# A change to a kernel

A Trainium2 kernel in Tile for eight cores. Each change is traced through the code before it is run; then its result is given, and at the end why.

## The inputs

From the reference program:

~~~python
kernel_name = 'mk_decoder_postln_d1_seqx_r2_754a04'
~~~

The reference program's inputs, by name, type and shape, before any split over the cores:

~~~text
x: bfloat16 [4, 2048, 512]
ctx_1024: bfloat16 [4, 154, 512]
fside_1x16xSxS2_0: bfloat16 [1, 16, 2048, 154]
L0_attn_Wq: bfloat16 [512, 512]
L0_attn_Wk: bfloat16 [512, 512]
L0_attn_fc1_w: bfloat16 [16, 1]
L0_attn_fc1_b: bfloat16 [16]
L0_attn_fc2_w: bfloat16 [512, 16]
L0_attn_fc2_b: bfloat16 [512]
L0_xattn_w_out: bfloat16 [512, 512]
L0_ffn_W_in: bfloat16 [512, 2048]
L0_ffn_b_in: bfloat16 [2048]
L0_ffn_W_out: bfloat16 [2048, 512]
L0_ffn_b_out: bfloat16 [512]
~~~

## The kernel

This version passes the check below.

~~~python
import math
import ml_dtypes
import numpy as np
import concourse.bass as bass
from concourse import mybir
from concourse.libnrt import (
    PhysicalAddress,
    get_dma_mask_from_physical,
    logical_to_physical_core_id,
)
ENG = mybir.EngineType
BF = mybir.dt.bfloat16
F32 = mybir.dt.float32
I16 = mybir.dt.int16
ACTF = mybir.ActivationFunctionType
ALU = mybir.AluOpType
AX = mybir.AxisListType
PSUM = bass.MemoryType.PSUM
D = 512
NT = 8
NK = 154
HD = 32
GW = 4 * NK
VW = 4 * (HD + 1)
GP = 640
FF = 2048
WCOLS = 2056
QMAX = 32767.0
EPS = 1e-5
SQRT_FMAX = float(np.float32(1.8446742e19))
ALL = [list(range(8))]
def input_shard_spec():
    eight = ("core_a", "core_b", "hbm")
    return {
        "x": (("core_a", "core_b"), None, None),
        "ctx_1024": (("core_a", "core_b"), None, None),
        "L0_ffn_W_in": (None, eight),
        "L0_ffn_W_out": (eight, None),
    }
def _tables():
    bf = ml_dtypes.bfloat16
    inv = np.float32(32.0) ** (-np.arange(0, D, 2, dtype=np.float32) / np.float32(D))
    ang = np.arange(2048, dtype=np.float32)[:, None] * inv[None, :].astype(np.float32)
    trig = np.stack([np.cos(ang.astype(np.float64)), np.sin(ang.astype(np.float64))])
    trig = trig.reshape(2, 2, 4, 2, 128, 2, 128)
    trig = trig.transpose(3, 6, 1, 0, 5, 2, 4).reshape(2, 128, 2, 2, 2, 512)
    low = np.arange(128)[None, :] <= np.arange(128)[:, None]
    causal = np.where(low, 0.0, -1e30)
    other = np.zeros((2, 128, 128), np.float32)
    other[0] = -1e30
    vinit = np.zeros((128, 4, 5, VW), np.float32)
    for pos in range(GW):
        vinit[pos % 128, :, pos // 128, (pos // NK) * 33 + 32] = 1.0
    consts = np.stack([np.eye(128), causal], axis=1)
    return trig.astype(bf), consts.astype(bf), other.astype(bf), vinit.astype(bf)
def _rank_address(arm, r):
    phys = logical_to_physical_core_id(
        arm.logical - arm.logical % 8 + r, arm.node_id_4, trn_type="TRN2"
    )
    return PhysicalAddress.from_phys(phys, node_id=arm.node_id_4)
def _send(cc, arm, r, dst, src, sem):
    to = _rank_address(arm, r)
    mask = get_dma_mask_from_physical(arm.pa.phys, to.phys)
    cc.remote_dma(
        dst, src, remote_sem=sem, pid=to.pnc, routing_id=to.rid, dma_engine_mask=mask
    )
    return bin(mask).count("1")
def _arrivals(arm, r, ranks):
    to = _rank_address(arm, r).phys
    return sum(
        bin(get_dma_mask_from_physical(_rank_address(arm, k).phys, to)).count("1") for k in ranks
    )
def kernel(tc, ins, outs):
    nc = tc.nc
    x_in = ins["x"]
    ctx_in = ins["ctx_1024"]
    fs = ins["fside_1x16xSxS2_0"]
    out = outs[0]
    trig_np, consts_np, other_np, vinit_np = _tables()
    trig_d = nc.inline_tensor(trig_np, name="trig_tab")
    consts_d = nc.inline_tensor(consts_np, name="consts_tab")
    other_d = nc.inline_tensor(other_np, name="other_tab")
    vinit_d = nc.inline_tensor(vinit_np, name="vinit_tab")
    eye32_d = nc.inline_tensor(np.eye(128, dtype=np.float32), name="eye32_tab")
    pid = nc.sync.partition_id()
    h = nc.sync.snap(pid % 2)
    const = tc.alloc_tile_pool(name="const", bufs=1)
    small = tc.alloc_tile_pool(name="small", bufs=6)
    consts = const.tile([128, 2, 128], BF, name="consts")
    ident, causal = consts[:, 0], consts[:, 1]
    other = const.tile([128, 128], BF, name="other")
    ident32 = const.tile([128, 128], F32, name="ident32")
    f1b = const.tile([128, 48], F32, name="f1b")
    f1bf = const.tile([128, 48], BF, name="f1bf")
    b1 = const.tile([48, 1], F32, name="b1")
    b1bf = const.tile([48, 1], BF, name="b1bf")
    fc2T = const.tile([48, D], BF, name="fc2T")
    Kbd = const.tile([128, 4, GW], BF, name="Kbd")
    Vblk = const.tile([128, 4, 5, VW], BF, name="Vblk")
    wout = const.tile([128, 4, D], BF, name="wout")
    wg = const.tile([128, 8, WCOLS], BF, name="wg")
    x_own = const.tile([128, NT, D], BF, name="x_own")
    binb = const.tile([128, 16], F32, name="binb")
    binbf = const.tile([128, 16], BF, name="binbf")
    boutr = const.tile([1, D], BF, name="boutr")
    ones1 = const.tile([1, 128], BF, name="ones1")
    ones32 = const.tile([1, 128], F32, name="ones32")
    mhalf = const.tile([128, 1], F32, name="mhalf")
    oparts = const.tile([128, NT, 2], F32, name="oparts")
    ocol = const.tile([128, NT], F32, name="ocol")
    rsc = const.tile([128, 3, NT], F32, name="rsc")
    hT = const.tile([48, 1024], BF, name="hT")
    amx = const.tile([128, NT], F32, name="amx")
    wam = const.tile([128, 4], F32, name="wam")
    wsc = const.tile([128, 4], F32, name="wsc")
    wq_n = const.tile([128, 2, 4, D], BF, name="slot_a")
    xT = const.tile([128, 4, 1024], BF, name="slot_b")
    warm = const.tile([128, 128], BF, name="warm")
    xs1 = tc.alloc_tile_pool(name="xs1", bufs=1)
    x1 = xs1.tile([128, NT, D], BF, name="x1")
    x1T = xs1.tile([128, NT, 4, 128], BF, name="x1T")
    s2 = tc.alloc_tile_pool(name="s2", bufs=2)
    biasp = tc.alloc_tile_pool(name="biasp", bufs=3)
    s1 = tc.alloc_tile_pool(name="s1", bufs=1)
    s1w = tc.alloc_tile_pool(name="s1w", bufs=2)
    trig = s1.tile([128, 2, 2, 2, 512], BF, name="trig")
    wT = s1.tile([128, 2, 4, D], BF, name="wT")
    kT = s1.tile([128, 2, 4, 512], BF, name="kT")
    kTo = s1.tile([128, 2, 4, 512], BF, name="kTo")
    qT = s1.tile([128, 4, 1024], BF, name="qT")
    ctxn = s1.tile([128, 2, D], BF, name="ctxn")
    fc2n = s1.tile([128, 4, 16], BF, name="fc2n")
    winn = s1.tile([128, 4, 256], BF, name="winn")
    woutn = s1.tile([128, 2, D], BF, name="woutn")
    wsend = s1.tile([128, WCOLS], BF, name="wsend")
    wirow = s1.tile([128, 2, D], BF, name="wirow")
    wi16 = s1.tile([128, 4, D], I16, name="wi16")
    wiq = s1.tile([128, 2, D], BF, name="wiq")
    ps = tc.alloc_tile_pool(name="ps", bufs=4, space=PSUM)
    fsv = fs[0].rearrange("a (i h p) k -> h i p a k", h=2, p=128)
    bias_t = {}
    def load_bias(t):
        bt = biasp.tile([128, 16, NK], BF, name="bias")
        nc.sync.dma_start(bt[:], fsv[bass.ds(h, 1), t].squeeze(0))
        bias_t[t] = bt
    xv = x_in[0].rearrange("(i h p) d -> h p i d", h=2, p=128)
    trig_v = trig_d[:, :, :, :, :, :]
    nc.scalar.dma_start(wq_n[:, 0], ins["L0_attn_Wk"][:, :].rearrange("(m p) d -> p m d", p=128))
    nc.sync.dma_start(consts[:], consts_d[:, :, :])
    nc.sync.dma_start(x_own[:, 0:4], xv[bass.ds(h, 1), :, 0:4].squeeze(0))
    nc.sync.dma_start(trig[:, 0], trig_v[bass.ds(h, 1), :, 0].squeeze(0))
    nc.sync.dma_start(x_own[:, 4:8], xv[bass.ds(h, 1), :, 4:8].squeeze(0))
    nc.sync.dma_start(wq_n[:, 1], ins["L0_attn_Wq"][:, :].rearrange("(m p) d -> p m d", p=128))
    nc.sync.dma_start(trig[:, 1], trig_v[bass.ds(h, 1), :, 1].squeeze(0))
    nc.sync.dma_start(other[:], other_d[:, :, :][bass.ds(h, 1)].squeeze(0))
    nc.vector.memset(warm[:], 0.0)
    nc.vector.memset(ctxn[:, 1], 0.0)
    nc.vector.memset(f1bf[:], 0.0)
    nc.vector.memset(b1bf[:], 1.0)
    nc.vector.memset(fc2T[:], 0.0)
    nc.vector.memset(ones1[:], 1.0)
    nc.vector.memset(ones32[:], 1.0)
    nc.vector.memset(mhalf[:], -0.5)
    nc.vector.memset(Kbd[:], 0.0)
    Pb = [s2.tile([128, GP], BF, name="P%d" % k, bufs=1) for k in range(3)]
    for p in Pb:
        nc.vector.memset(p[:, GW:GP], 0.0)
    nc.sync.dma_start(ctxn[:, 0], ctx_in[0, 0:128, :])
    nc.sync.dma_start(ctxn[0 : NK - 128, 1], ctx_in[0, 128:NK, :])
    nc.sync.dma_start(fc2n[:], ins["L0_attn_fc2_w"][:, :].rearrange("(m p) j -> p m j", p=128))
    f1row = ins["L0_attn_fc1_w"][:, :].rearrange("j o -> o j")
    nc.sync.dma_start(f1bf[:, 0:16], f1row.broadcast_to([128, 16]))
    nc.sync.dma_start(f1bf[:, 32:48], f1row.broadcast_to([128, 16]))
    b1col = ins["L0_attn_fc1_b"][:].unsqueeze(1)
    nc.sync.dma_start(b1bf[0:16], b1col)
    nc.sync.dma_start(b1bf[32:48], b1col)
    nc.sync.dma_start(fc2T[16:17, :], ins["L0_attn_fc2_b"][:].unsqueeze(0))
    nc.sync.dma_start(ident32[:], eye32_d[:, :])
    def load_later():
        nc.gpsimd.memset(Vblk[:, 0, 0, 0:1], 0.0)
        nc.sync.dma_start(Vblk[:], vinit_d[:, :, :, :])
        load_bias(0)
        nc.sync.dma_start(wout[:], ins["L0_xattn_w_out"][:, :].rearrange("(k p) f -> p k f", p=128))
        load_bias(1)
        nc.sync.dma_start(winn[:], ins["L0_ffn_W_in"][:, :].rearrange("(k p) f -> p k f", p=128))
        nc.sync.dma_start(woutn[:], ins["L0_ffn_W_out"][:, :].rearrange("(k p) f -> p k f", p=128))
        load_bias(2)
        nc.sync.dma_start(binbf[:], ins["L0_ffn_b_in"][:].rearrange("(f p) -> p f", p=128))
        nc.sync.dma_start(boutr[:], ins["L0_ffn_b_out"][:].unsqueeze(0))
    def load_values():
        for hh in range(4):
            lo = hh * NK
            while lo < (hh + 1) * NK:
                hi = min((hh + 1) * NK, (lo // 128 + 1) * 128)
                c, p0, n = lo // 128, lo % 128, hi - lo
                src = ctx_in[0, lo - hh * NK : hi - hh * NK, :].rearrange("k (g a d) -> k g a d", g=4, a=4)
                nc.gpsimd.dma_start(
                    Vblk[p0 : p0 + n, :, c, hh * 33 : hh * 33 + 32], src[:, :, hh, :]
                )
                lo = hi
    psb = tc.alloc_tile_pool(name="psb", bufs=2, space=PSUM)
    def big():
        return psb.tile([128, 2, 512], F32, name="big")
    def evac(dst, src, eng):
        if eng == 0:
            nc.vector.tensor_copy(dst, src)
        else:
            nc.scalar.copy(dst, src)
    def transpose_to(dst, srcs, eng):
        n = len(srcs)
        pt = ps.tile([128, 8, 128], BF, name="pm")
        for j, s in enumerate(srcs):
            nc.tensor.transpose(pt[:, j, :], s, ident)
        evac(dst, pt[:, 0:n, :], eng)
    def warm_up(n, pw=None):
        pw = pw[:] if pw else big()[:, 0]
        for j in range(n):
            nc.tensor.matmul(pw.rearrange("p (a c) -> p a c", a=4), warm[:],
                             warm[:].unsqueeze(1).broadcast_to([128, 4, 128]), start=True, stop=True)
    def weight_T(w, engs):
        for kt in range(0, 4, 2):
            transpose_to(
                wT[:, w, kt : kt + 2, :].rearrange("p a (m c) -> p (a m) c", m=4),
                [wq_n[:, w, m, (kt + a) * 128 : (kt + a + 1) * 128] for a in range(2) for m in range(4)],
                engs[kt // 2],
            )
    def x_T(n, engs):
        for kt in range(0, 4, 2):
            transpose_to(
                xT[:, kt : kt + 2, n * 512 : (n + 1) * 512].rearrange("p a (i c) -> p a i c", i=4),
                [x_own[:, n * 4 + i, (kt + a) * 128 : (kt + a + 1) * 128] for a in range(2) for i in range(4)],
                engs[kt // 2],
            )
    def project(w, n, dst, mp):
        cs = slice(n * 512, (n + 1) * 512)
        raw = s1w.tile([128, 2, 512], BF, name="raw")
        pp = big()
        for half in range(2):
            m = mp + 2 * half
            for kt in range(4):
                nc.tensor.matmul(
                    pp[:, half], wT[:, w, kt, m * 128 : (m + 1) * 128], xT[:, kt, cs],
                    start=kt == 0, stop=kt == 3,
                )
        nc.scalar.copy(raw[:], pp[:])
        co, si = (trig[:, n, j, mp].unsqueeze(1).broadcast_to([128, 2, 512]) for j in range(2))
        ta = s1w.tile([128, 2, 512], BF, name="ta")
        tb = s1w.tile([128, 2, 512], BF, name="tb")
        nc.vector.tensor_mul(ta[:], raw[:], co)
        nc.vector.tensor_mul(tb[:], raw[:], si)
        nc.vector.tensor_sub(dst[:, mp], ta[:, 0], tb[:, 1])
        nc.vector.tensor_add(dst[:, mp + 2], ta[:, 1], tb[:, 0])
    def prepare_fc():
        nc.vector.tensor_copy(f1b[:], f1bf[:])
        nc.vector.tensor_copy(b1[:], b1bf[:])
        pt = ps.tile([128, 8, 128], BF, name="pm")
        for m in range(4):
            nc.tensor.transpose(pt[0:16, m, :], fc2n[:, m, :], ident)
        for base in (0, 32):
            nc.scalar.copy(fc2T[base : base + 16, :].rearrange("p (m c) -> p m c", m=4), pt[0:16, 0:4, :])
    def prepare_keys():
        for c in range(2):
            n = 128 if c == 0 else NK - 128
            pt = ps.tile([128, 8, 128], BF, name="pm")
            for g in range(4):
                nc.tensor.transpose(pt[:, g, :], ctxn[:, c, g * 128 : (g + 1) * 128], ident)
            for a in range(4):
                evac(
                    Kbd[32 * a : 32 * a + 32, :, a * NK + c * 128 : a * NK + c * 128 + n],
                    pt[32 * a : 32 * a + 32, 0:4, 0:n], 0,
                )
    isq = 1.0 / math.sqrt(D)
    def scores(i, whose):
        w = (i + 1) * 128
        keys, mask = ((kT, causal), (kTo, other[:]))[whose]
        pst = big()
        for n in range((w + 511) // 512):
            c0, c1 = n * 512, min(w, n * 512 + 512)
            for m in range(4):
                nc.tensor.matmul(
                    pst[:, n, 0 : c1 - c0], qT[:, m, i * 128 : (i + 1) * 128], keys[:, n, m, 0 : c1 - c0],
                    start=m == 0, stop=m == 3,
                )
                if m == 0 and c1 == w:
                    nc.tensor.matmul(pst[:, n, i * 128 - c0 : w - c0], ident, mask, start=False, stop=False)
        junk = s1w.tile([128, 1024], BF, name="junk", bufs=1)
        nc.scalar.activation(
            junk[:, 0:w], pst[:].rearrange("p a b -> p (a b)")[:, 0:w], ACTF.Exp, scale=isq,
            accum_out=oparts[:, i, whose : whose + 1],
        )
    def row_scalars(i):
        o, r = ocol[:, i : i + 2], [rsc[:, j, i : i + 2] for j in range(3)]
        nc.vector.tensor_add(o, oparts[:, i : i + 2, 0], oparts[:, i : i + 2, 1])
        nc.vector.tensor_scalar(r[2], o, 1.0, 1e37, ALU.max, ALU.min)
        nc.vector.reciprocal(r[0], r[2])
        nc.vector.tensor_scalar(r[2], r[0], SQRT_FMAX, None, ALU.mult)
        nc.vector.tensor_mul(r[1], r[2], r[2])
        nc.vector.scalar_tensor_tensor(r[2], r[0], EPS, r[0], ALU.mult, ALU.mult)
        dgs = []
        for j in range(2):
            dg = s1w.tile([128, 128], F32, name="dg")
            nc.vector.tensor_scalar(dg[:], ident32[:], ocol[:, i + j : i + j + 1], None, ALU.mult)
            dgs.append(dg)
        return dgs
    def hidden16(i0, dgs):
        ph = ps.tile([128, 512], F32, name="pm")
        for j in range(2):
            nc.tensor.matmul(ph[0:48, j * 128 : (j + 1) * 128], f1b[:], dgs[j][:], start=True, stop=True)
        cs = slice(i0 * 128, i0 * 128 + 256)
        hF = s1w.tile([48, 256], F32, name="hF")
        hH = s1w.tile([48, 256], BF, name="hH")
        nc.scalar.activation(hF[32:48], ph[32:48, 0:256], ACTF.Relu, bias=b1[32:48])
        nc.scalar.activation(hT[0:32, cs], ph[0:32, 0:256], ACTF.Relu, bias=b1[0:32])
        nc.gpsimd.tensor_copy(hH[32:48], hF[32:48])
        nc.gpsimd.tensor_sub(hT[32:48, cs], hF[32:48], hH[32:48])
    n1 = {}
    def norm1_add(t):
        if t % 2 == 0:
            st = small.tile([128, 4, 2], F32, name="st", bufs=2)
            rs = small.tile([128, 4, 2], F32, name="rs1", bufs=2)
            n1[t] = ([], st, rs) + tuple(rsc[:, j, t : t + 2] for j in range(3))
        vs, st = n1[t - t % 2][:2]
        pa = ps.tile([128, D], F32, name="pm")
        nc.tensor.matmul(pa[:], hT[:, t * 128 : (t + 1) * 128], fc2T[:], start=True, stop=True)
        v = s1w.tile([128, D], F32, name="v", bufs=3)
        nc.vector.scalar_tensor_tensor(
            v[:], pa[:], 1.0, x_own[:, t], ALU.mult, ALU.add, accum_out=st[:, 0, t % 2 : t % 2 + 1]
        )
        vs.append(v)
    def norm1_mean(t0):
        vs, st, rs, sc, lim, eps = n1[t0]
        nc.vector.tensor_scalar(st[:, 1], st[:, 0], -1.0 / D, None, ALU.mult)
        nc.vector.tensor_mul(st[:, 3], st[:, 1], sc)
    def norm1_square(t):
        j = t % 2
        vs, st, rs, sc, lim, eps = n1[t - j]
        sq = s1w.tile([128, D], BF, name="sq", bufs=1)
        nc.scalar.activation(sq[:], vs[j][:], ACTF.Square, bias=st[:, 3, j : j + 1],
                             scale=sc[:, j : j + 1], accum_out=st[:, 2, j : j + 1])
    def norm1_scale(t0):
        vs, st, rs, sc, lim, eps = n1[t0]
        nc.vector.scalar_tensor_tensor(rs[:, 0], st[:, 2], 1.0 / D, eps, ALU.mult, ALU.add)
        nc.vector.tensor_tensor(rs[:, 2], st[:, 2], lim, ALU.is_le)
        for j in range(2):
            nc.gpsimd.tensor_tensor(rs[:, 1, j : j + 1], rs[:, 0, j : j + 1], mhalf[:], ALU.pow)
        nc.vector.tensor_mul(rs[:, 2], rs[:, 2], sc)
    def norm1_end(t):
        j = t % 2
        vs, st, rs, sc, lim, eps = n1[t - j]
        if j == 0:
            nc.vector.tensor_mul(rs[:, 3], rs[:, 1], rs[:, 2])
        nc.vector.tensor_scalar(x1[:, t], vs[j][:], st[:, 1, j : j + 1], rs[:, 3, j : j + 1], ALU.add, ALU.mult)
    def norm1_T(t):
        transpose_to(x1T[:, t], [x1[:, t, k * 128 : (k + 1) * 128] for k in range(4)], 1)
    def quant_w(step, cc):
        if step == 0:
            nc.vector.tensor_copy(binb[:], binbf[:])
            transpose_to(wirow[:].rearrange("p f (k c) -> p (f k) c", k=4),
                         [winn[:, kt, f * 128 : (f + 1) * 128] for f in range(2) for kt in range(4)], 0)
        elif step in (1, 2):
            f = step - 1
            nc.vector.tensor_reduce(wam[:, f : f + 1], wirow[:, f], AX.X, ALU.max, apply_absolute_value=True)
        elif step in (3, 4):
            f = step - 3
            nc.vector.tensor_reduce(
                wam[:, 2 + f : 3 + f], woutn[:, f], AX.X, ALU.max, apply_absolute_value=True
            )
        elif step == 5:
            nc.vector.tensor_scalar(wam[:], wam[:], 1e-8, None, ALU.max)
            nc.vector.reciprocal(wsc[:], wam[:])
            nc.vector.tensor_scalar(wsc[:], wsc[:], 127.0, None, ALU.mult)
        elif step == 6:
            for f in range(2):
                nc.vector.tensor_scalar(wi16[:, f], wirow[:, f], wsc[:, f : f + 1], 127.0, ALU.mult, ALU.min)
            nc.vector.tensor_copy(wiq[:], wi16[:, 0:2])
        elif step == 7:
            for f in range(2):
                nc.vector.tensor_scalar(
                    wi16[:, 2 + f], woutn[:, f], wsc[:, 2 + f : 3 + f], 127.0, ALU.mult, ALU.min
                )
            nc.vector.tensor_scalar(wsend[:, 2048:2056].bitcast(F32), wam[:], 1.0 / 127.0, None, ALU.mult)
            transpose_to(wsend[:, 0:1024].rearrange("p (k c) -> p k c", k=8),
                         [wiq[:, f, kt * 128 : (kt + 1) * 128] for kt in range(4) for f in range(2)], 0)
        elif step == 8:
            nc.vector.tensor_copy(wsend[:, 1024:2048].rearrange("p (f d) -> p f d", f=2), wi16[:, 2:4])
            return cc.remote_dma_broadcast_einops(
                wg[:], wsend[:], remote_sem=cc.sems[2], repeat="R p f -> S p R f"
            )
    lgs, nms, pts, atts, aTs, psl = {}, {}, {}, {}, {}, {}
    tos, vs2, bss = {}, {}, {}
    NU = 4 * NT
    def on_pe(u):
        return u < 16 or u % 4 == 1 or u == NU - 1
    def unit_logits(u):
        t, g = divmod(u, 4)
        bt = bias_t[t]
        nm = nms[u] = small.tile([128, 4], BF if on_pe(u) else F32, name="nmb" if on_pe(u) else "nm")
        lgs[u] = [psl["p"].tile([128, 512], F32, name="lg") for _ in range(2)]
        for b, lg in enumerate(lgs[u]):
            nc.tensor.matmul(
                lg[:, 0 : 2 * NK], ident,
                bt[:, 4 * g + 2 * b : 4 * g + 2 * b + 2, :].rearrange("p a k -> p (a k)"),
                start=True, stop=False,
            )
            nc.tensor.matmul(
                lg[:, 0 : 2 * NK], x1T[:, t, g, :], Kbd[:, g, b * 2 * NK : (b + 1) * 2 * NK],
                start=False, stop=True,
            )
            nc.vector.tensor_reduce(
                nm[:, 2 * b : 2 * b + 2], lg[:, 0 : 2 * NK].rearrange("p (a k) -> p a k", a=2), AX.X, ALU.max,
                negate=True,
            )
    def scale_max(u):
        nb = small.tile([128, 4], F32, name="nb")
        nc.vector.tensor_scalar(nb[:], nms[u][:], 1.0 / math.sqrt(HD), None, ALU.mult)
        nms[u] = nb
    def unit_exp(u):
        if on_pe(u):
            nm = nms.pop(u)
            for b, lg in enumerate(lgs.pop(u)):
                nc.tensor.matmul(
                    lg[:, 0 : 2 * NK].rearrange("p (a k) -> p a k", a=2), ident,
                    nm[:, 2 * b : 2 * b + 2].unsqueeze(2).broadcast_to([128, 2, NK]),
                    start=False, stop=True, skip_group_check=True,
                )
                nc.scalar.activation(
                    Pb[u % 3][:, b * 2 * NK : (b + 1) * 2 * NK], lg[:, 0 : 2 * NK],
                    ACTF.Exp, scale=1.0 / math.sqrt(HD),
                )
            return
        nb = nms.pop(u)
        for a in range(4):
            if a % 2 == 0:
                lg = lgs[u][a // 2]
            nc.scalar.activation(
                Pb[u % 3][:, a * NK : (a + 1) * NK], lg[:, (a % 2) * NK : (a % 2 + 1) * NK],
                ACTF.Exp, bias=nb[:, a : a + 1], scale=1.0 / math.sqrt(HD),
            )
        lgs.pop(u)
    def unit_T(u):
        pt = ps.tile([128, 8, 128], BF, name="pm")
        for c in range(5):
            nc.tensor.transpose(pt[:, c, :], Pb[u % 3][:, c * 128 : (c + 1) * 128], ident)
        PT = pts[u] = s2.tile([128, 5, 128], BF, name="PT")
        if u == NU - 1:
            nc.scalar.copy(PT[:, 0:3], pt[:, 0:3, :])
            nc.vector.tensor_copy(PT[:, 3:5], pt[:, 3:5, :])
        else:
            nc.scalar.copy(PT[:], pt[:, 0:5, :])
    def unit_pv(u):
        t, g = divmod(u, 4)
        PT = pts.pop(u)
        if g == 0:
            atts[t] = s2.tile([128, D], BF, name="att")
        pv = ps.tile([128, D], F32, name="pm")
        for c in range(5):
            nc.tensor.matmul(pv[:, 0:VW], PT[:, c, :], Vblk[:, g, c, :], start=c == 0, stop=c == 4)
        pv4 = pv[:, 0:VW].rearrange("p (a e) -> p a e", a=4)
        rc = small.tile([128, 4], F32, name="rc")
        nc.vector.reciprocal(rc[:], pv4[:, :, 32])
        if u + 3 in nms and not on_pe(u + 3):
            scale_max(u + 3)
        nc.vector.tensor_tensor(
            atts[t][:, g * 128 : (g + 1) * 128].rearrange("p (a e) -> p a e", a=4),
            pv4[:, :, 0:32], rc[:].unsqueeze(2).broadcast_to([128, 4, 32]), ALU.mult,
        )
    def tile_attT(t):
        att = atts.pop(t)
        aT = aTs[t] = s2.tile([128, 4, 128], BF, name="aT")
        transpose_to(aT[:], [att[:, k * 128 : (k + 1) * 128] for k in range(4)], 0 if 3 < t < NT - 1 else 1)
    def rstd(rs, var):
        nc.vector.tensor_scalar(rs[:, 0:1], var, EPS, None, ALU.add)
        nc.gpsimd.tensor_tensor(rs[:, 1:2], rs[:, 0:1], mhalf[:], ALU.pow)
    def tile_out(t, halves=1):
        aT = aTs.pop(t)
        w = D // halves
        tos[t] = []
        for c in range(halves):
            po = ps.tile([128, D], F32, name="pm")
            for k in range(4):
                nc.tensor.matmul(po[:, 0:w], aT[:, k, :], wout[:, k, c * w : (c + 1) * w], start=k == 0, stop=k == 3)
            tos[t].append(po)
    def tile_add(t, stats):
        v = vs2[t] = vlast[:, t - NT + 2] if stats else s2.tile([128, D], F32, name="v")
        pos = tos.pop(t)
        w = D // len(pos)
        bss[t] = small.tile([128, len(pos), 6], F32, name="bs%d" % len(pos))
        for c, po in enumerate(pos):
            cs = slice(c * w, (c + 1) * w)
            nc.vector.tensor_add(v[:, cs], po[:, 0:w], x1[:, t, cs])
            if stats:
                nc.vector.bn_stats(bss[t][:, c], v[:, cs])
    def tile_norm(t, x2):
        v, bs = vs2.pop(t), bss.pop(t)
        nc.vector.bn_stats(bs[:, 0], v[:])
        mv = small.tile([128, 2], F32, name="mv")
        nc.vector.bn_aggr(mv[:], bs[:])
        rs = small.tile([128, 2], F32, name="rs")
        rstd(rs, mv[:, 1:2])
        nc.gpsimd.tensor_scalar(x2[:, t], v[:], mv[:, 0:1], rs[:, 1:2], ALU.subtract, ALU.mult)
    def tile_stats(t):
        v, bs = vs2.pop(t), bss.pop(t)
        mv = small.tile([128, 2], F32, name="mv")
        nc.vector.bn_aggr(mv[:], bs[:])
        rs = small.tile([128, 2], F32, name="rs")
        rstd(rs, mv[:, 1:2])
        return v, mv, rs
    def tile_centre(t, parts, eng):
        v, mv, rs = parts
        if eng == 0:
            nc.vector.tensor_scalar(v[:], v[:], mv[:, 0:1], -1.0, ALU.subtract, ALU.mult)
        else:
            nc.scalar.activation(v[:], v[:], ACTF.Identity, bias=mv[:, 0:1], scale=-1.0)
    def tile_peak(t, parts):
        v, mv, rs = parts
        big_v = small.tile([128, 1], F32, name="big_v")
        nc.vector.tensor_reduce(big_v[:], v[:], AX.X, ALU.max, apply_absolute_value=True)
        return big_v
    def tile_apply(t, parts, x2):
        v, mv, rs = parts
        nc.vector.tensor_scalar(x2[:, t], v[:], rs[:, 1:2], -1.0, ALU.mult, ALU.mult)
    def tile_x2T(t, x2, x2T):
        transpose_to(x2T[:, :, t * 128 : (t + 1) * 128],
                     [x2[:, t, k * 128 : (k + 1) * 128] for k in range(4)], 1)
    order = tc.manual_schedule(engines={ENG.PE, ENG.DVE, ENG.Activation, ENG.Pool, ENG.SP})
    order.__enter__()
    with tc.collective(replica_groups=ALL, shared_outs=[kTo[:], wg[:]], sems=3) as cc:
        warm_up(8)
        weight_T(0, (0, 1))
        x_T(0, (0, 1))
        for n in range(2):
            for mp in range(2):
                project(0, n, kT[:, n], mp)
                if mp == 0:
                    if n == 0:
                        x_T(1, (1, 1))
                    else:
                        weight_T(1, (1, 1))
            for arm in tc.SwitchCoreId([ENG.Pool], n=256):
                _send(cc, arm, (arm.logical % 8) ^ 1, kTo[:, n], kT[:, n], cc.sems[n])
        load_later()
        for n in range(2):
            cc.wait_inc(cc.sems[n], 16, acquire=[kTo[:, n]])
        load_values()
        for n in range(2):
            for mp in range(2):
                project(1, n, qT[:, :, n * 512 : (n + 1) * 512], mp)
        prepare_fc()
        dg = {}
        def stage(k, t):
            if k == "r":
                dg[t] = row_scalars(t)
            elif k == "h":
                hidden16(t, dg.pop(t))
            else:
                {"a": norm1_add, "m": norm1_mean, "q": norm1_square, "s": norm1_scale, "e": norm1_end,
                 "t": norm1_T}[k](t)
        plan = {2: "r0", 3: "h0", 4: "r2 a0 a1 m0 q0 q1", 5: "s0 h2 e0 e1",
                6: "t0 t1 a2 a3 m2 q2 q3 r4", 7: "s2 h4 e2 e3"}
        for i in range(NT):
            scores(i, 0)
            scores(i, 1)
            if i == 0:
                prepare_keys()
            for k in {5: (0,), 6: (1, 2), 7: (3, 4)}.get(i, ()):
                quant_w(k, cc)
            for p in plan.get(i, "").split():
                stage(p[0], int(p[1]))
        x2 = const.tile([128, NT, D], BF, name="slot_a")
        x2T = const.tile([128, 4, 1024], BF, name="slot_b")
        extra = {}
        def at(s, f, *a):
            extra.setdefault(s, []).append((f, a))
        for s, p in enumerate(("", "a4", "a5 m4", "q4", "t2 q5", "s4 t3", "e4 e5", "t4", "t5 r6", "", "h6", "a6",
                               "a7 m6", "q6", "q7", "s6", "e6", "t6 e7", "t7")):
            for p in p.split():
                at(s, stage, p[0], int(p[1]))
        sent = []
        for k, s in ((5, 0), (6, 1), (7, 2), (8, 3)):
            at(s, lambda k: sent.append(quant_w(k, cc)), k)
        def tile_max(t):
            nc.vector.tensor_reduce(amx[:, t : t + 1], x2[:, t], AX.X, ALU.max, apply_absolute_value=True)
        for t in range(NT - 1):
            at(4 * t + 7, tile_attT, t)
            if t < NT - 2:
                at(4 * t + 8, tile_out, t)
                at(4 * t + 9, tile_add, t, False)
                at(4 * t + 10, tile_norm, t, x2)
            if t < NT - 3:
                at(4 * t + 15, tile_max, t)
            if t < NT - 4:
                at(4 * t + 16, tile_x2T, t, x2, x2T)
        psb.release()
        psl["p"] = tc.alloc_tile_pool(name="psl", bufs=4, space=PSUM, reuse_waits="tile")
        for s in range(NU):
            if s < NU:
                if s % 4 == 0 and s >= 4 and s // 4 + 2 < NT:
                    load_bias(s // 4 + 2)
                unit_logits(s)
            if 0 <= s - 2 < NU:
                unit_T(s - 2)
            if 0 <= s - 3 < NU:
                unit_pv(s - 3)
            for f, a in extra.pop(s, ()):
                f(*a)
            if s < NU:
                unit_exp(s)
        assert max(extra, default=-1) < NU
        u, a, z = NU - 1, NT - 2, NT - 1
        vlast = const.tile([128, 4, D], F32, name="x_own")
        unit_T(u - 1)
        unit_pv(u - 2)
        tile_max(a - 1)
        unit_T(u)
        tile_out(a)
        unit_pv(u - 1)
        unit_pv(u)
        tile_add(a, True)
        tile_attT(z)
        tile_x2T(a - 2, x2, x2T)
        tile_x2T(a - 1, x2, x2T)
        pa = tile_stats(a)
        tile_out(z, 2)
        warm_up(6, ps.tile([128, 512], F32, name="pm"))
        tile_centre(a, pa, 1)
        tile_add(z, True)
        pz = tile_stats(z)
        tile_centre(z, pz, 0)
        peak_a = tile_peak(a, pa)
        peak_z = tile_peak(z, pz)
        for t, pk, pp_ in ((a, peak_a, pa), (z, peak_z, pz)):
            nc.vector.tensor_scalar(amx[:, t : t + 1], pk[:], pp_[2][:, 1:2], None, ALU.mult)
        cc.wait_inc(cc.sems[2], sent[-1], acquire=[wg[:]])
    psx = {"p": ps, "n": "pm"}
    def global_amax(cols, tag, between, weights):
        mine = const.tile([128, 1], BF, name="mx_mine" + tag)
        every = const.tile([128, 8], BF, name="mx_all" + tag)
        nc.vector.tensor_reduce(mine[:], cols, AX.X, ALU.max, apply_absolute_value=True)
        with tc.collective(replica_groups=ALL, shared_outs=[every[:]], sems=1) as cc:
            (recv,) = cc.sems
            inc = cc.remote_dma_broadcast_einops(every[:], mine[:], remote_sem=recv, repeat="R p f -> S p (R f)")
            between()
            cc.wait_inc(recv, inc, acquire=[every[:]])
        red = const.tile([128, 1], BF, name="mx_red" + tag)
        nc.vector.tensor_reduce(red[:], every[:], AX.X, ALU.max)
        pr = psx["p"].tile([128, 8, 128], BF, name=psx["n"])
        nc.tensor.transpose(pr[0:1, 0, :], red[:], ident)
        one = const.tile([1, 1], BF, name="mx_one" + tag)
        nc.vector.tensor_reduce(one[:], pr[0:1, 0, :], AX.X, ALU.max)
        pr2 = psx["p"].tile([128, 512], F32, name=psx["n"])
        nc.tensor.matmul(pr2[:, 0:1], ones1[:], one[:], start=True, stop=True)
        am = const.tile([128, 1], F32, name="mx_am" + tag)
        nc.vector.tensor_scalar(am[:], pr2[:, 0:1], 1e-8, None, ALU.max)
        sc = const.tile([128, 1], F32, name="mx_sc" + tag)
        warm_up(3, psx["p"].tile([128, 512], F32, name=psx["n"]))
        nc.vector.reciprocal(sc[:], am[:])
        out_sc = weights(am)
        return sc, out_sc
    def last_x2():
        pass
    gsc = const.tile([128, 8, 2], F32, name="gsc")
    osc = const.tile([128, 8, 2], F32, name="osc")
    wsc_all = wg[:, :, 2048:2056].bitcast(F32)
    def weight_scales(dst, j):
        def run(am):
            nc.vector.tensor_scalar(dst[:], wsc_all[:, :, j : j + 2], am[:], 1.0 / QMAX, ALU.mult, ALU.mult)
        return run
    sc1, _ = global_amax(amx[:], "a", last_x2, weight_scales(gsc, 0))
    psl["p"].release()
    ps.release()
    s1w.release()
    s1.release()
    biasp.release()
    s2.release()
    xs1.release()
    ffn = tc.alloc_tile_pool(name="ffn", bufs=1)
    fw = tc.alloc_tile_pool(name="fw", bufs=3)
    ps3 = tc.alloc_tile_pool(name="ps3", bufs=4, space=PSUM, reuse_waits="tile")
    psx.update(p=ps3, n="pf")
    xi = ffn.tile([128, 4, 1024], I16, name="xi")
    xq = ffn.tile([128, 4, 1024], BF, name="xq")
    def quantize_x(n):
        cs = slice(n * 512, (n + 1) * 512)
        for kt, eng in ((0, 0), (2, 1), (1, 0), (3, 1)):
            nc.vector.tensor_scalar(xi[:, kt, cs], x2T[:, kt, cs], sc1[:], QMAX, ALU.mult, ALU.mult)
            evac(xq[:, kt, cs], xi[:, kt, cs], eng)
    hid = ffn.tile([128, 2, 16, 512], BF, name="hid")
    hacc = ffn.tile([128, 2, 16], F32, name="hacc")
    for n in range(2):
        cs = slice(n * 512, (n + 1) * 512)
        if n == 0:
            quantize_x(0)
        for f in range(16):
            if (n, f) == (0, 2):
                tile_apply(a, pa, x2)
                tile_apply(z, pz, x2)
                for t in (a, z):
                    pt = ps3.tile([128, 8, 128], BF, name="pf")
                    for k in range(4):
                        nc.tensor.transpose(pt[:, k, :], x2[:, t, k * 128 : (k + 1) * 128], ident)
                    nc.vector.tensor_copy(x2T[:, :, t * 128 : (t + 1) * 128], pt[:, 0:4, :])
                quantize_x(1)
            fp, fo = divmod(f, 2)
            pf = ps3.tile([128, 512], F32, name="pf")
            for kt in range(4):
                c0 = kt * 256 + fo * 128
                nc.tensor.matmul(pf[:], wg[:, fp, c0 : c0 + 128], xq[:, kt, cs], start=kt == 0, stop=kt == 3)
            nc.scalar.activation(
                hid[:, n, f], pf[:], ACTF.Gelu, bias=binb[:, f : f + 1], scale=gsc[:, fp, fo : fo + 1]
            )
            nc.vector.tensor_reduce(
                hacc[:, n, f : f + 1], hid[:, n, f], AX.X, ALU.max, apply_absolute_value=True
            )
    pys = {}
    def ffn2_start(t, halves=1):
        w = D // halves
        pys[t] = []
        for c in range(halves):
            py = ps3.tile([128, D], F32, name="py")
            nc.tensor.matmul(py[:, 0:w], ones1[:], boutr[:, c * w : (c + 1) * w], start=True, stop=False)
            pys[t].append(py)
    def ffn2_step(t, f, c=0):
        w = D // len(pys[t])
        c0 = 1024 + (f % 2) * 512 + c * w
        nc.tensor.matmul(
            pys[t][c][:, 0:w], hid[:, t // 4, f, (t % 4) * 128 : (t % 4 + 1) * 128],
            wg[:, f // 2, c0 : c0 + w], start=False, stop=f == 15,
        )
    def gap2():
        ffn2_start(0)
        ffn2_start(1)
    sc2, _ = global_amax(hacc[:].rearrange("p a b -> p (a b)"), "b", gap2, weight_scales(osc, 2))
    yall = ffn.tile([128, NT, 8, D], BF, name="yall")
    ov = out[:, :, :].rearrange("b (i h p) d -> i p b h d", h=2, p=128)
    def quantize(n, fs):
        for f in fs:
            hi = fw.tile([128, 512], I16, name="hi")
            nc.vector.tensor_scalar(hi[:], hid[:, n, f], sc2[:], QMAX, ALU.mult, ALU.mult)
            o = osc[:, f // 2, f % 2 : f % 2 + 1]
            if f % 2:
                nc.scalar.activation(hid[:, n, f], hi[:], ACTF.Copy, scale=o)
            else:
                nc.vector.tensor_scalar(hid[:, n, f], hi[:], o, None, ALU.mult)
    def norm3(ts):
        parts = []
        for t in ts:
            v = fw.tile([128, D], F32, name="v3")
            n = len(pys[t])
            w = D // n
            bs = small.tile([128, n, 6], F32, name="bs%d" % n)
            for c in range(n):
                cs = slice(c * w, (c + 1) * w)
                nc.vector.tensor_add(v[:, cs], pys[t][c][:, 0:w], x2[:, t, cs])
                nc.vector.bn_stats(bs[:, c], v[:, cs])
            mv = small.tile([128, 2], F32, name="mv")
            nc.vector.bn_aggr(mv[:], bs[:])
            rs = small.tile([128, 2], F32, name="rs")
            rstd(rs, mv[:, 1:2])
            parts.append((v, mv, rs))
        ys = []
        for v, mv, rs in parts:
            y = fw.tile([128, D], BF, name="y")
            nc.vector.tensor_scalar(y[:], v[:], mv[:, 0:1], rs[:, 1:2], ALU.subtract, ALU.mult)
            ys.append(y)
        return ys
    def ship(cc, t, y):
        for arm in tc.SwitchCoreId([ENG.Pool, ENG.SP], n=256):
            r = arm.logical % 8
            if r:
                _send(cc, arm, 0, yall[:, t, r], y[:], cc.sems[t])
            else:
                nc.sync.dma_start(ov[t, :, 0, 0], y[:])
    def collect(cc, t):
        for arm in tc.SwitchCoreId([ENG.Pool, ENG.SP], n=256):
            if arm.logical % 8 == 0:
                cc.wait_inc(cc.sems[t], _arrivals(arm, 0, range(1, 8)), acquire=[yall[:, t]])
                nc.sync.dma_start(ov[t, :, 0, 1], yall[:, t, 1])
                for b in range(1, 4):
                    nc.sync.dma_start(ov[t, :, b], yall[:, t, 2 * b : 2 * b + 2])
    with tc.collective(replica_groups=ALL, shared_outs=[yall[:]], sems=NT) as cc:
        cc.wait_entry_barrier(synchronizes=[yall[:]])
        quantize(0, range(16))
        for f in range(16):
            for t in range(2):
                ffn2_step(t, f)
        quantize(1, range(4))
        for t in range(2, NT):
            n = 2 if t == NT - 1 else 1
            ffn2_start(t, n)
            for c in range(n):
                for f in range(16):
                    ffn2_step(t, f, c)
            if t == 2:
                for k, y in enumerate(norm3((0, 1))):
                    ship(cc, k, y)
                quantize(1, range(4, 16))
                collect(cc, 0)
                collect(cc, 1)
            (y,) = norm3((t,))
            ship(cc, t, y)
            collect(cc, t)
    order.__exit__(None, None, None)
    for p in (ps3, fw, ffn, small, const):
        p.release()
~~~

## The check

Each version is built for the chip and then run in the instruction-level simulator with its race detector on. The run must end, and the outputs must be finite and agree with the reference within bounds. A version can fail by a data race, a semaphore race, a deadlock, NaN or inf, wrong values, a read of memory that it has not written, or a refusal by the build. The simulator fills memory that was never written with NaN and refuses most reads of bytes that still belong to an earlier tile. Tile gives a tile its slot at its first write; tiles of one tag take their slots in the order in which the code first writes them, while other ready work may be reordered; a deadlock over slots is found when the kernel is built.

## Change 1, to the kernel above

~~~diff
--- before.py
+++ after.py
@@ -402,10 +402,12 @@
                 bt[:, 4 * g + 2 * b : 4 * g + 2 * b + 2, :].rearrange("p a k -> p (a k)"),
                 start=True, stop=False,
             )
-            nc.tensor.matmul(
-                lg[:, 0 : 2 * NK], x1T[:, t, g, :], Kbd[:, g, b * 2 * NK : (b + 1) * 2 * NK],
-                start=False, stop=True,
-            )
+            for a in (2 * b, 2 * b + 1):
+                rows = slice(32 * a, 32 * a + 32)
+                nc.tensor.matmul(
+                    lg[:, (a % 2) * NK : (a % 2 + 1) * NK], x1T[rows, t, g, :], Kbd[rows, g, a * NK : (a + 1) * NK],
+                    start=False, stop=a % 2 == 1, tile_position=(32 * a, 0),
+                )
             nc.vector.tensor_reduce(
                 nm[:, 2 * b : 2 * b + 2], lg[:, 0 : 2 * NK].rearrange("p (a k) -> p a k", a=2), AX.X, ALU.max,
                 negate=True,
~~~

### Trace

1. The diff has one hunk, in `unit_logits`. The one matmul per bank with K=128, `x1T[:, t, g, :]` against `Kbd[:, g, b*2*NK:(b+1)*2*NK]`, becomes two matmuls with K=32, for a in (2b, 2b+1). They touch partitions 32a..32a+31 of `x1T` and `Kbd`, columns (a%2)*154..(a%2+1)*154 of `lg`, the stop flag, and a new `tile_position=(32*a, 0)`. No semaphore, pool tag, tile or shape changes.

2. Are the values the same? `prepare_keys` writes `Kbd[32 * a : 32 * a + 32, :, a * NK + c * 128 : ...]` over a `memset(Kbd[:], 0.0)`. Head a therefore lives only in rows 32a..32a+31 and columns 154a..154a+153. In the old product over columns 0..307 (b=0), rows 32..127 gave zeros for head 0. The new a=0 uses rows 0..31 and columns 0..153; a=1 uses rows 32..63 and columns 154..307. For b=1, a=2 uses rows 64..95, Kbd columns 308..461, lg columns 0..153; a=3 uses rows 96..127, Kbd columns 462..615, lg columns 154..307. The sums match, so the arithmetic closes.

3. Are the operands legal and written? Both operands start at the same partition, 0, 32, 64 or 96, and the position equals that start with column 0, because the output starts at PSUM partition 0. The Trainium skill's TensorE page asks for exactly that. `x1T[:, t]` comes from `norm1_T(t)`; tile 0 from the "t0" stage before the loop, tile 7 from "t7" at step 18, before step 28. The moving width is 154, one bank is 512 fp32. No byte is unwritten.

4. Do the accumulation flags hold? The ident matmul has `start=True` over columns 0..307, clearing the bank's bits and setting those columns. Each K=32 matmul has `start=False` and adds to its half. The stop flag is on the second half only; the skill's PSUM page says it has no observable effect on hardware. How a group check takes a half without a stop is not shown. The later `skip_group_check=True` matmul in `unit_exp` adds over both halves as before. Numerically this closes.

5. Which matmuls can run at the same time? Take u=0, b=0. PE order is ident with K=128 (all four row groups), a=0 on row group 0, a=1 on row group 1, both into `lgs[0][0]`. The ident matmul shares row groups with each follower. Between a=0 and a=1, no row group is shared. The TensorE page states that matmuls at different row tiles run concurrently, starting about 4 ns apart, where 154 columns take about 64 ns warm.

6. Do the two touch the same bank and quadrants? `lg` is one [128, 512] F32 tile, 2 KiB per partition, one bank. a=0 writes columns 0..153 and a=1 columns 154..307, both with M=128, so all four quadrants. Disjoint columns do not separate them: the PSUM page says different row tiles may not access one bank at the same time, that software must synchronize, and that the pair measured at 4 or more columns raises the collision error.

7. Does anything order the pair? Both are PE instructions under `manual_schedule`, adjacent in the code with no instruction between. Tile gives two TensorE instructions on one bank queue order only, which does not cover row tiles. Issue order, and even completion in program order, does not prevent overlap of the streams. No semaphore wait stands between them. The suspicion stays open and leads to a collision.

8. Other trips: u=13 (t=3, g=1) has the same pair in each of its two banks, as does u=31. The following `tensor_reduce` waits for the last PE write through Tile's dependency, so the DVE read adds no fault. With four `lg` slots and two tiles per unit, slot reuse is unchanged, so no deadlock is introduced.

9. Weighing: values, operand starts and first writes close. The unfinished stop on the first half is a smaller doubt. The fault met first is in the first `unit_logits(0)`: two row-tiled writes into one bank and the same quadrants, unordered. The forecast is a PSUM bank conflict reported as a race; the remaining chance is that the simulator does not model row-tile overlap.

Verdict before the run: it fails with a data race (chance of passing: 17 in 100).

### Result

The version failed with a data race.

~~~text
concourse.bass_interp.WorkerRaceCondition: Worker process crashed during simulation: 1 (exit code 1), 2 (exit code 1), 3 (exit code 1), 4 (exit code 1), 5 (exit code 1), 6 (exit code 1), 7 (exit code 1), 8 (exit code 1)
Worker 1 raised bass_rust.PsumBankConflict: PSUM bank conflict (core 0): PE WRITE(lg_1292) and the earlier PE WRITE(lg_1292) both use PSUM bank 4, partitions 0-31, and nothing orders them: the earlier instruction is PE instruction #570 and engine PE is only synchronized with PE instructions through #564. PSUM collision: two Tensor Engine matmuls from different row tiles (stationary operands at SBUF partitions 0 and 32, tiling mode 32x128) write the same PSUM bank quadrant (partitions 0-127 and 0-127) without ordering. The PE array runs different row tiles of one tiling mode concurrently; on tr [cut]
Prior Instruction I-1295 :  PE Matmult out=[dt.float32@lg_1292_set:[[512, 128], [1, 154]]] in=[dt.bfloat16@Kbd_110_set:[[2464, 32], [1, 154]], dt.bfloat16@x1T_135_set:[[4096, 32], [1, 128]]] start_tensor_calc=False stop_tensor_calc=False tile_size=(32, 128) tile_position=(0, 0) ldweights=False  layer=timed_kernel
Current Instruction I-1296 :  PE Matmult out=[dt.float32@lg_1292_set+154:[[512, 128], [1, 154]]] in=[dt.bfloat16@Kbd_110_set+79002:[[2464, 32], [1, 154]], dt.bfloat16@x1T_135_set+131072:[[4096, 32], [1, 128]]] start_tensor_calc=False stop_tensor_calc=True tile_size=(32, 128) tile_position=(32, 0) ldweights=False  update:S[PE_88]+=3 layer=timed_kernel
Prior Instruction Traceback:
File "kernel.py", line 601, in kernel
unit_logits(s)
File "kernel.py", line 407, in unit_logits
nc.tensor.matmul(
~~~

## Trying a fix

Steps 5 to 7 found it: I-1295 (partitions 0-31, PE #570) and I-1296 (partitions 32-63) write `lg_1292`, bank 4; PE is synchronized only through #564. Each bank needs one row tile: a 64-row matmul covers both heads, since free banks are lacking. The message is cut after "on tr".

~~~diff
--- before.py
+++ after.py
@@ -403,10 +403,9 @@
                 start=True, stop=False,
             )
-            for a in (2 * b, 2 * b + 1):
-                rows = slice(32 * a, 32 * a + 32)
-                nc.tensor.matmul(
-                    lg[:, (a % 2) * NK : (a % 2 + 1) * NK], x1T[rows, t, g, :], Kbd[rows, g, a * NK : (a + 1) * NK],
-                    start=False, stop=a % 2 == 1, tile_position=(32 * a, 0),
-                )
+            rows = slice(64 * b, 64 * b + 64)
+            nc.tensor.matmul(
+                lg[:, 0 : 2 * NK], x1T[rows, t, g, :], Kbd[rows, g, b * 2 * NK : (b + 1) * 2 * NK],
+                start=False, stop=True, tile_position=(64 * b, 0),
+            )
             nc.vector.tensor_reduce(
                 nm[:, 2 * b : 2 * b + 2], lg[:, 0 : 2 * NK].rearrange("p (a k) -> p a k", a=2), AX.X, ALU.max,
~~~

Rows 64b to 64b+63 hold both heads of bank b, and the zeros in `Kbd` keep them apart, so the sums stay. Row tiles 0 and 64 now write different `lg` tiles, and slot reuse passes through the exponentials. The new risk is the 64-row position, or a conflict seen between the full-height `ident` write and the tile at 64 in the second bank. Their tiling modes differ, so both risks weigh little. Chance of passing: 90 in 100.

The patched version passed the check.

The run confirms that 64-row tiles at 0 and 64, each in its own `lg` bank, end with agreeing values; the patched version was not run on a chip. The patch cures the fault without added waits. It gives up the per-head split: each matmul again multiplies one head's rows by the other head's zeros in `Kbd`. "Each bank needs one row tile" is too strong: a semaphore wait between the two writes would also order them.

## Why change 1 failed

The deciding rule is in the message and the Trainium skill's PSUM page: different row tiles of one tiling mode may not access one bank quadrant at the same time, and software must order them. Before the change, the K=128 matmul occupied all row groups, so no second row tile wrote the bank. The fault is not the simulator's alone: that page reports error 1004 measured for such pairs at four or more fp32 columns. This kernel on a chip was not run.

The trace in hindsight. The forecast was right, and by the right cause; steps 5 to 7 decided it and hold.

The closing doubt, that the simulator may not model row-tile overlap, is settled: it does. The doubt in steps 4 and 9 about a first half without a stop was a guess; the run reached simulation, so the build did not refuse it. The patched version has no such half. The values of the 32-row form, which step 2 argues, were not run to the end; the patched version bears out the same argument for 64 rows only.

To carry over. When a matmul is split by contraction rows into several tile positions, check that no two unordered matmuls on different row tiles of one tiling mode write the same PSUM bank and quadrant, even at disjoint columns; queue order on TensorE does not separate them.
